# A change to a kernel

A Trainium2 kernel in Tile. Each change is traced through the code before it is run; then its result is given, and at the end why.

## The inputs

From the reference program:

~~~python
kernel_name = 'mk_adj_seq_d4_adj_256_b119c5'
~~~

The reference program's inputs, by name, type and shape:

~~~text
x: float32 [3327, 256]
adj: int32 [3327, 3327]
L0_gnn_Wt: float32 [64, 256]
L0_gnn_bt: float32 [64]
L0_gnn_Wa: float32 [1, 64]
L0_gnn_ba: float32 [1]
L0_gnn_Wp: float32 [256, 64]
L0_gnn_bp: float32 [256]
L0_gnn_gamma: float32 [256]
L0_gnn_beta: float32 [256]
L1_gnn_w_qkv: float32 [256, 768]
L1_gnn_w_proj: float32 [256, 256]
L1_gnn_b_proj: float32 [256]
L1_gnn_w1: float32 [256, 1024]
L1_gnn_b1: float32 [1024]
L1_gnn_w2: float32 [1024, 256]
L1_gnn_b2: float32 [256]
L1_gnn_g1: float32 [256]
L1_gnn_be1: float32 [256]
L1_gnn_g2: float32 [256]
L1_gnn_be2: float32 [256]
L2_gnn_w_qkv: float32 [256, 768]
L2_gnn_w_proj: float32 [256, 256]
L2_gnn_b_proj: float32 [256]
L2_gnn_w1: float32 [256, 1024]
L2_gnn_b1: float32 [1024]
L2_gnn_w2: float32 [1024, 256]
L2_gnn_b2: float32 [256]
L2_gnn_g1: float32 [256]
L2_gnn_be1: float32 [256]
L2_gnn_g2: float32 [256]
L2_gnn_be2: float32 [256]
L3_gnn_w_qkv: float32 [256, 768]
L3_gnn_w_proj: float32 [256, 256]
L3_gnn_b_proj: float32 [256]
L3_gnn_w1: float32 [256, 1024]
L3_gnn_b1: float32 [1024]
L3_gnn_w2: float32 [1024, 256]
L3_gnn_b2: float32 [256]
L3_gnn_g1: float32 [256]
L3_gnn_be1: float32 [256]
L3_gnn_g2: float32 [256]
L3_gnn_be2: float32 [256]
~~~

## The kernel

This version passes the check below. Parts that the changes do not touch are left out, as marked.

~~~python
from contextlib import ExitStack
import concourse.bass as bass
import concourse.tile as tile
from concourse import mybir
from concourse.masks import make_identity
from concourse._compat import with_exitstack
FP = mybir.dt.float32
BF = mybir.dt.bfloat16
I32 = mybir.dt.int32
AF = mybir.ActivationFunctionType
ALU = mybir.AluOpType
AX = mybir.AxisListType
PSUM = bass.MemoryType.PSUM
DRAM = bass.MemoryType.DRAM
P = 128
N = 3327
D = 256
HEADS = 8
HD = D // HEADS
FF = 1024
H0 = 64
# ... lines 22 to 26 left out
NB = (N + P - 1) // P
ROWS = [min(P, N - i * P) for i in range(NB)]
GROUPS = [list(range(g, min(g + 4, NB))) for g in range(0, NB, 4)]
SW = 1024
SCH = [(c, min(SW, N - c)) for c in range(0, N, SW)]
TB = 4
U32 = mybir.dt.uint32
CAPS = [40, 24, 22, 21, 20, 20, 19, 19, 18, 18, 17, 17, 17,
        16, 16, 15, 15, 15, 14, 14, 13, 13, 12, 12, 11, 10]
LMAX = CAPS[0]
NSEG = 16
SEG = NB * P // NSEG
# ... lines 39 to 46 left out
def general_path(ctx: ExitStack, tc: tile.TileContext, ins, out: bass.AP):
    nc = tc.nc
    const = ctx.enter_context(tc.tile_pool(name="const", bufs=1))
    dram = ctx.enter_context(tc.tile_pool(name="dram", bufs=1, space=DRAM))
    ps_big = ctx.enter_context(tc.tile_pool(name="ps_big", bufs=2, space=PSUM))
    ps_tr = ctx.enter_context(tc.tile_pool(name="ps_tr", bufs=2, space=PSUM))
    ps_acc = ctx.enter_context(tc.tile_pool(name="ps_acc", bufs=2, space=PSUM))
    small = ctx.enter_context(tc.tile_pool(name="small", bufs=4))
    ident = const.tile([P, P], FP, name="ident")
# ... lines 56 to 58 left out
    ones = const.tile([P, P], FP, name="ones")
# ... lines 60 to 62 left out
    x_sb = const.tile([P, NB, D], FP, name="x_sb")
# ... lines 64 to 71 left out
        mv = small.tile([P, 4, 2], FP, tag="mv", name=f"mv_{name}")
# ... lines 73 to 77 left out
    with tc.tile_pool(name="l0", bufs=1) as l0, tc.tile_pool(name="l0w", bufs=2) as l0w:
# ... lines 79 to 82 left out
        row = l0.tile([1, 3 * D + 2 * H0 + 1], FP, name="row")
        at = {}
# ... lines 85 to 92 left out
        wtT = l0.tile([P, 2, H0], FP, name="wtT")
        wpT = l0.tile([H0, D], FP, name="wpT")
        pt = ps_tr.tile([P, TB, P], FP, tag="tr", name="pt_w")
# ... lines 96 to 106 left out
        gam_b = over_partitions("gamma", D)
        bet_b = over_partitions("beta", D)
        wa_b = over_partitions("Wa", H0)
        ba_b = over_partitions("ba", 1)
        h_sb = l0.tile([P, NB, H0 + 1], FP, name="h_sb")
        nc.vector.memset(h_sb, 1.0)
        for blocks in GROUPS:
# ... lines 114 to 121 left out
            xT = l0w.tile([P, 2, 512], FP, tag="xT", name=f"xT_{g}")
# ... lines 123 to 129 left out
                nc.tensor.matmul(ps[:r, :H0], ones[0:1, :r], at["bt"], start=False, stop=True)
                nc.scalar.copy(h_sb[:r, i, :H0], ps[:r, :H0])
        ph = ps_acc.tile([P, D], FP, tag="acc", name="phsum")
# ... lines 133 to 149 left out
            a32 = l0w.tile([P, N], I32, tag="a32", name=f"a32_{i}")
            nc.sync.dma_start(a32[:r], ins["adj"][i * P:i * P + r, :])
            abf = l0w.tile([P, N], BF, tag="abf", name=f"abf_{i}")
# ... lines 153 to 208 left out
            nT = l0w.tile([H0, P], FP, tag="nT", name=f"nT_{i}")
# ... lines 210 to 212 left out
            nc.tensor.matmul(ps[:r], ones[0:1, :r], at["bp"], start=False, stop=True)
# ... lines 214 to 223 left out
    work = ctx.enter_context(tc.tile_pool(name="work", bufs=2))
# ... lines 225 to 241 left out
        pt = ps_tr.tile([P, TB, P], FP, tag="tr", name=f"ptc_{L}")
# ... lines 243 to 256 left out
        mv, rs = moments([x_sb[:, i, :] for i in blocks], f"{L}_{g}")
        pb = ps_big.tile([P, 2, 512], FP, tag="big", name=f"pn_{L}_{g}")
# ... lines 259 to 265 left out
        hT = work.tile([P, 2, 512], FP, tag="hT", name=f"hT_{L}_{g}")
# ... lines 267 to 285 left out
    class Block:
# ... lines 287 to 297 left out
            S = self.S[h] = scp.tile([P, N], FP, tag="S", name=f"S_{self.id}_{h}")
            part = small.tile([P, len(SCH)], FP, tag="part", name=f"part_{self.id}_{h}")
# ... lines 300 to 315 left out
        def values(self, h):
# ... lines 317 to 325 left out
            before = None
            for n, ks in enumerate(GROUPS):
                pt = ps_tr.tile([P, TB, P], FP, tag="tr", name=f"pt_{self.id}_{h}_{n}")
# ... lines 329 to 332 left out
                full = len([k for k in ks if ROWS[k] == P])
                for j0, j1, kr in ((0, full, P), (full, len(ks), ROWS[-1])):
                    if j1 > j0:
                        copy = nc.scalar.copy if n % 2 == 0 else nc.vector.tensor_copy
# ... lines 337 to 339 left out
                before = ks, sT
# ... lines 341 to 343 left out
        def rest(self):
            return [self.project, self.norm, self.up, self.down]
        def project(self):
            r, w = self.r, self.w
            some = small.tile([P, HEADS], FP, tag="some", name=f"some_{self.id}")
# ... lines 349 to 357 left out
            pt = ps_tr.tile([P, TB, P], FP, tag="tr", name=f"pto_{self.id}")
# ... lines 359 to 362 left out
            ps = ps_acc.tile([P, D], FP, tag="acc", name=f"ppr_{self.id}")
# ... lines 364 to 367 left out
            xi = x_sb[:r, self.i, :]
            nc.vector.tensor_add(xi, xi, ps[:r])
        def norm(self):
            r = self.r
            xi = x_sb[:, self.i, :]
            mv, rs = moments([xi], f"f{self.id}")
            xn = work.tile([P, D], FP, tag="xn", name=f"xf_{self.id}")
            nc.vector.tensor_scalar(xn, xi, mv[:, 0, 0:1], rs[:, 0:1], ALU.subtract, ALU.mult)
            pt = ps_tr.tile([P, TB, P], FP, tag="tr", name=f"ptf_{self.id}")
            for c in range(2):
                nc.tensor.transpose(pt[:, c, :r], xn[:r, c * P:(c + 1) * P], ident[:r, :r])
            self.fT = work.tile([P, 2, P], FP, tag="fT", name=f"fT_{self.id}")
            norm_T(self.fT, pt, self.w["g2"], self.w["be2"], r)
        def up(self):
            r, w = self.r, self.w
            pb = ps_big.tile([P, 2, 512], FP, tag="big", name=f"pu_{self.id}")
            pb = pb.rearrange("p a (b c) -> p (a b) c", c=P)
            for f in range(FF // P):
                for c in range(2):
                    nc.tensor.matmul(pb[:, f, :r], w["w1"][:, c, f * P:(f + 1) * P],
                                     self.fT[:, c, :r], start=(c == 0), stop=(c == 1))
            self.gT = work.tile([P, FF // P, P], FP, tag="gT", name=f"gT_{self.id}")
            for f in range(FF // P):
                nc.scalar.activation(self.gT[:, f, :r], pb[:, f, :r], AF.Gelu_apprx_tanh,
                                     bias=w["b1"][:, f:f + 1])
        def down(self):
            r, w, i = self.r, self.w, self.i
            ps = ps_acc.tile([P, D], FP, tag="acc", name=f"pd_{self.id}")
# ... lines 396 to 399 left out
            xi = x_sb[:r, i, :]
# ... lines 401 to 403 left out
    for L in LAYERS:
        w = load_weights(L)
        for blocks in GROUPS:
            qkv(L, w, blocks)
        late = []
        before = None
        for i in range(NB):
            b = Block(L, w, i)
            for h in range(HEADS):
                scores = b.scores(h)
                if before is not None:
                    pb, ph = before
# ... lines 416 to 421 left out
                    if ph == HEADS - 1:
                        late = pb.rest()
                for _ in scores:
                    pass
                before = (b, h)
        b, h = before
        for _ in b.values(h):
# ... lines 429 to 444 left out
def sparse_path(ctx, tc, ins, out, dram, flag):
    nc = tc.nc
    const = ctx.enter_context(tc.tile_pool(name="s_const", bufs=1))
    small = ctx.enter_context(tc.tile_pool(name="s_small", bufs=4))
    ident = const.tile([P, P], FP, name="s_ident")
# ... lines 450 to 452 left out
    ones = const.tile([P, P], FP, name="s_ones")
    nc.vector.memset(ones, 1.0)
    ones_bf = const.tile([P, P], BF, name="s_ones_bf")
    nc.vector.memset(ones_bf, 1.0)
    perm = const.tile([P, NB], I32, name="perm")
    rank = const.tile([P, NB], FP, name="rank")
# ... lines 459 to 479 left out
    class Norm:
        def __init__(self, n, name):
            self.n, self.name = n, name
            self.mv = small.tile([P, 4, 2], FP, tag="mv", name=f"mv_{name}")
        def stats(self, j, v):
            st = small.tile([P, 6], FP, tag="st", name=f"st_{self.name}_{j}")
            nc.vector.bn_stats(st, v)
            nc.vector.bn_aggr(self.mv[:, j, :], st)
        def scale(self):
            n = self.n
            self.rs = rsqrt(self.mv[:, :n, 1], n, self.name)
            self.nm = small.tile([P, 4], FP, tag="nm", name=f"nm_{self.name}")
            nc.vector.scalar_tensor_tensor(self.nm[:, :n], self.mv[:, :n, 0], -1.0, self.rs,
                                           ALU.mult, ALU.mult)
        def turn(self, j, v, work, pb):
            xn = work.tile([P, D], FP, tag="xn", name=f"xn_{self.name}_{j}")
            nc.scalar.activation(xn, v, AF.Identity, bias=self.nm[:, j:j + 1],
                                 scale=self.rs[:, j:j + 1])
            for c in range(2):
                nc.tensor.transpose(pb[c][:, j * P:(j + 1) * P], xn[:, c * P:(c + 1) * P], ident)
        def out(self, dst, pb, gain, shift):
            n = self.n * P
            for c in range(2):
                nc.scalar.activation(dst[:, c, :n], pb[c][:, :n], AF.Identity,
                                     bias=shift[:, c:c + 1], scale=gain[:, c:c + 1])
    def get(L, name):
        return ins[f"L{L}_gnn_{name}"]
    def gains(L, names, pool, ps, tag):
        cols = pool.tile([16, P], FP, tag="cols", name=f"cols{tag}_{L}")
        o, at = 0, {}
        for name in names:
            n = get(L, name).shape[0] // P
            nc.sync.dma_start(cols[o:o + n, :], get(L, name).rearrange("(c p) -> c p", p=P))
            at[name] = (o, n)
            o += n
        pt = ps(f"ptc{tag}_{L}")
        nc.tensor.transpose(pt[:, :o], cols[:o, :], ident[:o, :o])
        pv = pool.tile([P, 16], FP, tag="pv" + tag, name=f"pv{tag}_{L}")
        nc.scalar.copy(pv[:, :o], pt[:, :o])
        return {k: pv[:, a:a + n] for k, (a, n) in at.items()}
    def load_qkv(L, pool, ps):
        w = pool.tile([P, 2, 3 * D], FP, tag="w_qkv", name=f"s_w_qkv_{L}")
        nc.sync.dma_start(w, get(L, "w_qkv").rearrange("(c p) n -> p c n", p=P))
        return {"w_qkv": w, **gains(L, ("g1", "be1"), pool, ps, "a")}
    with tc.tile_pool(name="a", bufs=1) as a, tc.tile_pool(name="aw", bufs=2) as aw, \
            tc.tile_pool(name="a_tp", bufs=2, space=PSUM) as a_tp, \
            tc.tile_pool(name="a_ps", bufs=3, space=PSUM) as a_ps, \
            tc.tile_pool(name="a_acc", bufs=1, space=PSUM) as a_acc:
        def bank(name):
            return a_ps.tile([P, 512], FP, tag="bank", name=name)
        seg_i = a.tile([P, SEG], I32, name="seg_i")
        nc.gpsimd.iota(seg_i, pattern=[[1, SEG]], base=1, channel_multiplier=0)
        seg1 = a.tile([P, SEG], BF, name="seg1")
        nc.vector.tensor_copy(seg1, seg_i)
        rows_i = a.tile([P, NB], I32, name="rows_i")
        nc.gpsimd.iota(rows_i, pattern=[[P, NB]], base=0, channel_multiplier=1)
        off_i = a.tile([P, NSEG, 8], I32, name="off_i")
        nc.gpsimd.iota(off_i, pattern=[[SEG, NSEG], [0, 8]], base=0, channel_multiplier=0)
        off = a.tile([P, NSEG, 8], FP, name="off")
# ... lines 539 to 541 left out
        tri = a.tile([P, P], BF, name="tri")
        nc.vector.tensor_scalar(tri, tri_i, 0.0, None, ALU.is_gt)
# ... lines 544 to 549 left out
        part = a.tile([P, 1], FP, name="part")
        nc.vector.tensor_copy(part, part_i)
        x_sb = a.tile([P, NB, D], FP, name="s_x")
        nc.vector.memset(x_sb[96:P, NB - 1, :], 0.0)
        for i in range(NB):
            nc.gpsimd.indirect_dma_start(
                out=x_sb[:ROWS[i], i, :], out_offset=None, in_=ins["x"],
                in_offset=bass.IndirectOffsetOnAxis(ap=rows_i[:ROWS[i], i:i + 1].bitcast(U32), axis=0))
        wt_raw = a.tile([H0, D], FP, name="s_wt_raw")
# ... lines 559 to 568 stand in the diff
        zero = a.tile([1, KVW[1]], FP, name="zero")
        nc.vector.memset(zero, 0.0)
        nc.vector.memset(zero[:, 2 * D:2 * D + 1], float(N))
        nc.scalar.dma_start(kv[1][0:1, :], zero)
        nd = LMAX + 1
        deg = a.tile([P, NB], FP, name="deg")
        nc.vector.memset(deg, 0.0)
        lists = a.tile([P, NB, LMAX], FP, name="lists")
        OH = a.tile([P, NB, nd], BF, name="OH")
# ... lines 578 to 583 stand in the diff
            def load(self):
                i, r = self.i, self.r
# ... lines 586 to 596 stand in the diff
                    ks = list(range(k0, min(k0 + 7, NB)))
                    pt = a_tp.tile([P, 8, P], BF, tag="tp", name=f"s_ptb_{i}_{k0}")
# ... lines 599 to 612 stand in the diff
                nc.vector.scalar_tensor_tensor(tmp, cand, 0.0, off, ALU.is_gt, ALU.mult)
                nc.vector.tensor_add(tmp, cand, tmp)
                c2 = tmp.rearrange("p a b -> p (a b)")
                for k in range(0, LMAX, 8):
                    top = lists[:, i, k:k + 8]
                    nc.vector.max(out=top, in_=c2)
# ... lines 619 to 634 stand in the diff
                pb = bank(f"s_pb_row_{c0}")
# ... lines 636 to 700 stand in the diff
                self.g, self.blocks = g, GROUPS[g]
                self.n = len(self.blocks)
                self.pa = a_acc.tile([P, 512], FP, tag="av", name=f"s_pa_{g}")
                self.pc = a_acc.tile([P, 512], FP, tag="den", name=f"s_pc_{g}")
            def sums(self, half, aT):
                c0 = half * 2 * P
                for k in range(NB):
                    r = ROWS[k]
                    nc.tensor.matmul(self.pa[:, c0:c0 + 2 * P], S.hs[:r, k, :P], aT[:r, k, :],
# ... lines 710 to 719 stand in the diff
                self.sc = aw.tile([H0 + 1, 512], FP, tag="sc", bufs=1, name=f"s_sc_{g}")
                nc.scalar.copy(self.sa[:, :w], self.pa[:, :w])
                nc.scalar.copy(self.sc[:, :w], self.pc[:H0 + 1, :w])
            def back(self):
                g, n, b0 = self.g, self.n, self.blocks[0]
                pb = bank(f"s_pback_{g}").rearrange("p (b d) -> p b d", d=P)
                for j in range(n):
                    nc.tensor.matmul(pb[:, j, :H0 + 1], self.sc[:, j * P:(j + 1) * P],
                                     ident[:H0 + 1, :H0 + 1], start=True, stop=False)
                    nc.tensor.matmul(pb[:, j, :H0], self.sa[:, j * P:(j + 1) * P], S.fold,
                                     start=False, stop=True)
                self.acc = aw.tile([P, 4, H0 + 1], FP, tag="acc", bufs=1, name=f"s_acc_{g}")
                nc.scalar.copy(self.acc[:, :n, :], pb[:, :n, :H0 + 1])
            def soft(self):
                g, n, b0 = self.g, self.n, self.blocks[0]
                def sv(name):
                    t = aw.tile([P, 4], FP, tag="s_" + name, bufs=1, name=f"s_{name}_{g}")
                    return t[:, :n]
                sg = S.s[:, b0:b0 + n]
                dg = deg[:, b0:b0 + n]
                nc.vector.tensor_copy(dg, self.acc[:, :n, H0])
                top = sv("top")
                nc.vector.tensor_scalar(top, dg, float(LMAX), None, ALU.min)
# ... lines 743 to 757 stand in the diff
                nc.vector.tensor_scalar(ga, dg, 0.0, None, ALU.is_gt)
                nc.vector.tensor_scalar(fa, non, 0.0, None, ALU.is_gt)
                nc.vector.tensor_scalar(tt, ga, -NEG0, NEG0, ALU.mult, ALU.add)
                nc.vector.tensor_mul(m1, sg, ga)
                nc.vector.tensor_add(m1, m1, tt)
                nc.vector.tensor_scalar(tt, fa, -1.0, 1.0, ALU.mult, ALU.add)
                nc.vector.tensor_mul(m0, sg, tt)
                nc.vector.scalar_tensor_tensor(m0, fa, NEG0, m0, ALU.mult, ALU.add)
# ... lines 766 to 771 left out
            def mix(self):
                g, n, b0, acc = self.g, self.n, self.blocks[0], self.acc
                m1, m0, tt = self.m1, self.m0, self.tt
                z = aw.tile([P, 4], FP, tag="s_z", bufs=1, name=f"s_z_{g}")[:, :n]
                nc.vector.tensor_mul(z, deg[:, b0:b0 + n], m1)
# ... lines 777 to 782 left out
                nb = self.nb = aw.tile([P, 4, H0], FP, tag="nb", bufs=1, name=f"s_nb_{g}")[:, :n]
                t3 = aw.tile([P, 4, H0], FP, tag="t3", bufs=1, name=f"s_t3_{g}")[:, :n]
                nc.vector.tensor_sub(t3, S.hsum[:, None, :].to_broadcast(shape), acc[:, :n, :H0])
                nc.vector.tensor_mul(t3, t3, m0[:, :, None].to_broadcast(shape))
                nc.vector.tensor_mul(nb, acc[:, :n, :H0], m1[:, :, None].to_broadcast(shape))
                nc.vector.tensor_add(nb, nb, t3)
            def project(self):
                g, n = self.g, self.n
# ... lines 791 to 806 stand in the diff
                self.n0 = Norm(self.n, f"l0_{self.g}")
                for k, ps in enumerate(self.ps):
                    xg = x_sb[:, b0 + 2 * k:b0 + 2 * k + 2, :]
                    nc.vector.tensor_add(xg, xg, ps)
                for j, i in enumerate(self.blocks):
# ... lines 812 to 825 stand in the diff
            def turn1(self):
                g = self.g
                self.hT = aw.tile([P, 2, 512], FP, tag="hT", name=f"s_hT_{g}")
                pb = [bank(f"s_pn_{g}_{c}") for c in range(2)]
                for j, i in enumerate(self.blocks):
                    self.n1.turn(j, x_sb[:, i, :], aw, pb)
                self.n1.out(self.hT, pb, S.w1["g1"], S.w1["be1"])
            def qkv(self, j0):
                if j0 == 0:
                    self.ql = aw.tile([P, 4, D + LMAX], FP, tag="ql", name=f"ql_{self.g}")
                for j in range(j0, min(j0 + 2, self.n)):
                    i = self.blocks[j]
                    pk, pq = bank(f"s_pk_{i}"), bank(f"s_pq_{i}")
                    for ps, c0, c1 in ((pk, D, 3 * D), (pq, 0, D)):
                        for c in range(2):
                            nc.tensor.matmul(ps[:, :c1 - c0], self.hT[:, c, j * P:(j + 1) * P],
                                             S.w1["w_qkv"][:, c, c0:c1],
                                             start=(c == 0), stop=(c == 1))
                    kvr = aw.tile([P, 2 * D], FP, tag="kvr", name=f"s_kvr_{i}")
                    nc.scalar.copy(kvr, pk)
                    nc.scalar.mul(self.ql[:, j, :D], pq[:, :D], -HD ** -0.5)
                    nc.scalar.dma_start(kv[1][1 + i * P:1 + (i + 1) * P, :2 * D], kvr)
            def store(self):
                n, b0 = self.n, self.blocks[0]
                nc.vector.tensor_copy(self.ql[:, :n, D:].bitcast(I32), lists[:, b0:b0 + n, :])
                rows = t1[b0 * P:(b0 + n) * P, :].rearrange("(b p) c -> p b c", p=P)
                nc.scalar.dma_start(rows[:, :, :D], x_sb[:, b0:b0 + n, :])
# ... lines 853 to 866 stand in the diff
            c0 = i % 2 * P
# ... lines 868 to 895 stand in the diff
        nc.vector.tensor_copy(more[0][:, :nd - 1], before[:, 1:])
        cur = 0
        for sh in (1, 2, 4, 8, 16, 32):
            nc.vector.tensor_add(more[1 - cur][:, :nd], more[cur][:, :nd],
                                 more[cur][:, sh:sh + nd])
            cur = 1 - cur
        more = more[cur][:, :nd]
        t = aw.tile([P, NB, nd], FP, tag="v", name="t_more")
        nc.vector.tensor_mul(t, OH, more[:, None, :].to_broadcast([P, NB, nd]))
# ... lines 905 to 915 stand in the diff
        rank_b = rank[:, :, None].to_broadcast([P, NB, NB])
        nc.vector.tensor_tensor(hib, rank_b, lim[:, None, :].to_broadcast([P, NB, NB]), ALU.is_ge)
        hi = a.tile([P, NB], FP, name="hi")
        nc.vector.tensor_reduce(hi, hib, AX.X, ALU.add)
        lo = a.tile([P, NB], BF, name="lo")
# ... lines 921 to 927 stand in the diff
        ids = aw.tile([P, NB, 2, NB], BF, tag="abf", bufs=3, name="ids")
        nc.vector.tensor_tensor(hib, num[:, None, :NB].to_broadcast([P, NB, NB]),
                                hi[:, :, None].to_broadcast([P, NB, NB]), ALU.is_equal)
        nc.vector.tensor_mul(ids[:, :, 0, :], hib, num[:, :NB, None].to_broadcast([P, NB, NB]))
        nc.vector.tensor_scalar(ids[:, :, 1, :], hib, part, None, ALU.mult)
        pp = bank("pp_perm")
        for i in range(NB):
            nc.tensor.matmul(pp[:, :2 * NB], oh_lo[:, i, :],
                             ids[:, i, :, :].rearrange("p a b -> p (a b)"),
                             start=(i == 0), stop=(i == NB - 1))
        pf = a.tile([P, 2 * NB], FP, name="pf")
        nc.vector.tensor_copy(pf, pp[:, :2 * NB])
# ... lines 940 to 946 stand in the diff
        nc.vector.tensor_reduce(cnt, full, AX.X, ALU.add)
        bad = a.tile([P, NB], FP, name="bad")
        nc.vector.tensor_tensor(bad, deg, cnt, ALU.not_equal)
        worst = const.tile([P, 1 + nd], FP, name="worst")
        nc.vector.memset(worst, 0.0)
        nc.vector.tensor_reduce(worst[:, 0:1], bad, AX.X, ALU.add)
        first = [min([b for b in range(NB) if CAPS[b] <= d], default=NB) for d in range(nd)]
        top = a.tile([1, nd], FP, name="top")
        d = 0
        while d < nd:
            e = d
            while e < nd and first[e] == first[d]:
                e += 1
            nc.vector.memset(top[:, d:e], float(P * first[d]))
            d = e
        nc.vector.tensor_tensor(worst[0:1, 1:], more[0:1, :], top, ALU.is_gt)
        nc.vector.tensor_scalar(worst[0:1, 1:2], before[0:1, 0:1], 1.0, None, ALU.is_gt)
    big = ctx.enter_context(tc.tile_pool(name="b1", bufs=1))
    wts = ctx.enter_context(tc.tile_pool(name="b_wts", bufs=1))
    ring = ctx.enter_context(tc.tile_pool(name="b_ring", bufs=NBUF))
    work = ctx.enter_context(tc.tile_pool(name="b_work", bufs=2))
# ... lines 968 to 975 left out
    pads = big.tile([P, sum(CAPS)], BF, name="pads")
# ... lines 977 to 979 left out
    bias3 = big.tile([96, 2, D], BF, name="bias3")
    nc.vector.memset(bias3, 0.0)
    def bank(name):
        return ps_b.tile([P, 512], FP, tag="b", name=name)
    def ybank(name):
        return ps_y.tile([P, 512], FP, tag="y", name=name)
    def load_rest(L):
        w = gains(L, ("g2", "be2", "b1", "b2"), wts, bank, "b")
        for name, c, n in (("w_proj", 2, D), ("w1", 2, FF), ("w2", 8, D)):
# ... lines 989 to 991 left out
        part3 = work.tile([P, 2 * D], FP, tag="kvr", name=f"s_part_{L}")[:96, :D].bitcast(BF)
        row = room[:96, :]
        nc.vector.memset(row, 0.0)
        for p in (0, 32, 64):
            for k, name in enumerate(("b_proj", "b2")):
                nc.sync.dma_start(row[p:p + 1, k * D:(k + 1) * D], get(L, name)[None, :])
        for p in (0, 32, 64):
            nc.vector.tensor_copy(part3, row)
            nc.vector.tensor_copy(bias3[p:p + 1, :, :].rearrange("p a b -> p (a b)"),
                                  part3[p:p + 1, :])
            if p < 64:
                nc.vector.tensor_sub(row, row, part3)
# ... lines 1004 to 1008 left out
    ORDER = [b for k in range(NB // 2) for b in (NB - 1 - k, k + 1)][:NB - 1] + [0]
    CHUNK, at = {}, 0
    for n in [CB - 1] + [CB] * ((NB - CB - 2) // CB) + [2, 1]:
        for b in ORDER[at:at + n]:
# ... lines 1013 to 1016 left out
    class Layer:
# ... lines 1018 to 1082 left out
        def values(self, b, s0):
# ... lines 1084 to 1095 left out
            for s in range(0, n, 2):
                m = min(2, n - s) * D
                nc.tensor.matmul(self.po[b][:, :m], ident, vw[:, s * D:s * D + m],
                                 start=(s0 + s == 0), stop=(s0 + s + 2 >= S),
                                 skip_group_check=True)
# ... lines 1101 to 1103 left out
        def block(self, b):
# ... lines 1105 to 1110 left out
            def copy():
                c["o"] = work.tile([P, D], FP, tag="o", name=f"o_{L}_{b}")
                nc.scalar.copy(c["o"], self.po[b][:, :D])
            def fold():
                nc.vector.tensor_add(c["o"], c["o"], self.po[b][:, D:])
            def turn():
                for k in range(2):
                    nc.tensor.transpose(self.po[b][:, k * P:(k + 1) * P],
                                        c["o"][:, k * P:(k + 1) * P], ident)
# ... lines 1120 to 1122 left out
            def project():
                ps = self.po[b][:, D:]
# ... lines 1125 to 1128 left out
            def add():
                nc.vector.tensor_add(x, x, self.po.pop(b)[:, D:])
                n2.stats(chunk.index(b), x)
                if b == chunk[-1]:
                    self.long += self.chunk(chunk, n2)
                    at = ORDER.index(b) + 1
                    turns = sum(len(slots[i]) for i in ORDER[at:at + CB])
                    turns = 5 if at == NB - 1 else turns - 2
                    self.rate = sum(cost for cost, _ in self.long) / max(turns, 1)
            return [lambda: None, copy, lambda: None, fold, turn, copy_T, project, lambda: None, add]
        def chunk(self, blocks, n2):
            L, w, nxt = self.L, self.w, self.nxt
            n = len(blocks) * P
            b0 = blocks[0]
# ... lines 1143 to 1147 left out
            def turns(key, tag):
                def turn(j):
                    if j == 0:
                        c[tag] = [ybank(f"p{tag}_{L}_{b0}_{k}") for k in range(2)]
                    c[key].turn(j, x[j], work, c[tag])
                return [both(*(lambda j=j: turn(j) for j in js[k:k + 2])) for k in js[::2]]
            def cols(tag):
                return one.tile([P, 2, CB * P], FP, tag="hT", name=f"{tag}T_{L}_{b0}")
# ... lines 1156 to 1163 left out
            def gelu(f):
                g = c["gT", f] = work.tile([P, CB * P], FP, tag="gT", bufs=4,
                                           name=f"gT_{L}_{b0}_{f}")
                nc.scalar.activation(g[:, :n], c.pop(("pu", f))[:, :n], AF.Gelu_apprx_tanh,
                                     bias=w["b1"][:, f:f + 1])
            def down(f):
# ... lines 1170 to 1172 left out
                last = f == FF // P - 1
# ... lines 1174 to 1182 left out
                    nc.tensor.matmul(c["py"][e][:, :n], w["w2"][:, f, e * P:(e + 1) * P],
                                     g[:, :n], start=(f == 0), stop=last)
            def shift():
                c["yT"] = cols("y")
                for e in range(2):
                    nc.scalar.activation(c["yT"][:, e, :n], c["py"][e][:, :n], AF.Identity,
                                         bias=w["b2"][:, e:e + 1])
# ... lines 1190 to 1195 left out
            def add(j):
                k = j % 2 * D
                nc.vector.tensor_add(x[j], x[j], c["pd", j // 2 * 2][:, k:k + D])
                if nxt is not None:
                    if j == 0:
                        c["n1"] = Norm(len(blocks), f"n{L}_{b0}")
                    c["n1"].stats(j, x[j])
            def qkv(j):
                b = blocks[j]
                room = bank if j % 2 else ybank
                pk, pq = c["pk", j], c["pq", j] = room(f"pk_{L}_{b}"), room(f"pq_{L}_{b}")
                for ps, c0, c1 in ((pk, D, 3 * D), (pq, 0, D)):
                    for e in range(2):
                        nc.tensor.matmul(ps[:, :c1 - c0], c["hT"][:, e, j * P:(j + 1) * P],
                                         nxt["w_qkv"][:, e, c0:c1], start=(e == 0), stop=(e == 1))
# ... lines 1211 to 1216 left out
            def store(j):
                b = blocks[j]
                r = ROWS[b]
                nc.gpsimd.indirect_dma_start(
                    out=out, in_=t2[:r, b, :D], in_offset=None,
                    out_offset=bass.IndirectOffsetOnAxis(ap=perm[:r, b:b + 1].bitcast(U32), axis=0))
# ... lines 1223 to 1254 left out
        def some(self):
            if self.short:
                self.short.pop(0)()
            self.credit = min(self.credit + self.rate, 8.0)
            while self.long and self.credit > 0:
                cost, step = self.long.pop(0)
                self.credit -= cost
                step()
            if self.short:
                self.short.pop(0)()
# ... lines 1265 to 1320 left out
    arrays, ins = {}, {}
# ... lines 1322 to 1324 left out
        ins[name] = nc.dram_tensor(f"in_{name}_dram", a.shape, _mybir.dt.from_np(a.dtype), kind="ExternalInput").ap()
# ... lines 1326 to 1330 left out
~~~

## The check

Each version is built for the chip and then run in the instruction-level simulator with its race detector on. The run must end, and the outputs must be finite and agree with the reference within bounds. A version can fail by a data race, a semaphore race, a deadlock, NaN or inf, wrong values, a read of memory that it has not written, or a refusal by the build. The simulator fills memory that was never written with NaN and refuses most reads of bytes that still belong to an earlier tile. Tile gives a tile its slot at its first write; tiles of one tag take their slots in the order in which the code first writes them, while other ready work may be reordered; a deadlock over slots is found when the kernel is built.

## Change 1, to the kernel above

~~~diff
--- before.py
+++ after.py
@@ -559,10 +559,10 @@
         nc.sync.dma_start(wt_raw, ins["L0_gnn_Wt"])
         wp_raw = a.tile([P, 2, H0], FP, name="s_wp_raw")
         nc.sync.dma_start(wp_raw, ins["L0_gnn_Wp"].rearrange("(c p) h -> p c h", p=P))
-        nrow = 3 * D + 2 * H0 + 1
+        nrow = 2 * D + 2 * H0 + 1
         row = a.tile([1, nrow], FP, name="s_row")
         o = 0
-        for name, n in (("gamma", D), ("beta", D), ("bp", D), ("bt", H0), ("Wa", H0), ("ba", 1)):
+        for name, n in (("gamma", D), ("beta", D), ("bt", H0), ("Wa", H0), ("ba", 1)):
             src = ins[f"L0_gnn_{name}"]
             nc.sync.dma_start(row[:, o:o + n], src if len(src.shape) == 2 else src[None, :])
             o += n
@@ -578,6 +578,10 @@
         rest_tri = a.tile([P, P], BF, name="rest_tri")
         nc.vector.tensor_sub(rest_tri, ones_bf, tri)
         places = a_acc.tile([P, 512], FP, tag="places", name="places")
+        none = a.tile([P, 4 * nd], BF, name="none")
+        nc.vector.memset(none, 0.0)
+        nc.tensor.matmul(places[:, :4 * nd], ones_bf, none, start=True, stop=True,
+                         skip_group_check=True)
         class Block:
             def __init__(self, i):
                 self.i, self.r = i, ROWS[i]
@@ -586,11 +590,14 @@
                 a32 = aw.tile([P, N], I32, tag="a32", bufs=3, name=f"s_a32_{i}")
                 for p0, p1 in (((0, P),) if r == P else ((0, r // 16 * 16), (r // 16 * 16, r))):
                     nc.sync.dma_start(a32[p0:p1], ins["adj"][i * P + p0:i * P + p1, :])
+                self.a32 = a32
+            def sign(self):
+                i, r = self.i, self.r
                 self.abf = aw.tile([P, PADDED], BF, tag="abf", bufs=3, name=f"s_abf_{i}")
-                nc.gpsimd.memset(self.abf[:, N:], 0.0)
+                (nc.vector if i < 3 else nc.gpsimd).memset(self.abf[:, N:], 0.0)
                 if r < P:
                     nc.gpsimd.memset(self.abf[96:P, :], 0.0)
-                nc.scalar.sign(self.abf[:r, :N], a32[:r])
+                nc.scalar.sign(self.abf[:r, :N], self.a32[:r])
             def turn(self, aT):
                 i = self.i
                 for k0 in range(0, NB, 7):
@@ -599,14 +606,15 @@
                     for m, k in enumerate(ks):
                         nc.tensor.transpose(pt[:, m, :], self.abf[:, k * P:(k + 1) * P], ident_bf)
                     nc.scalar.copy(aT[:, k0:k0 + len(ks), :], pt[:, :len(ks), :])
-            def candidates(self):
+            def candidates(self, part=None):
                 i = self.i
-                v = aw.tile([P, NSEG, SEG], BF, tag="v", name=f"s_v_{i}")
-                nc.vector.tensor_mul(v, self.abf.rearrange("p (s c) -> p s c", c=SEG),
-                                     seg1[:, None, :].to_broadcast([P, NSEG, SEG]))
-                self.cand = aw.tile([P, NSEG, 8], FP, tag="cand", name=f"cand_{i}")
-                for s in range(NSEG):
-                    nc.vector.max(out=self.cand[:, s, :], in_=v[:, s, :])
+                if not part:
+                    v = self.v = aw.tile([P, NSEG, SEG], BF, tag="v", name=f"s_v_{i}")
+                    nc.vector.tensor_mul(v, self.abf.rearrange("p (s c) -> p s c", c=SEG),
+                                         seg1[:, None, :].to_broadcast([P, NSEG, SEG]))
+                    self.cand = aw.tile([P, NSEG, 8], FP, tag="cand", name=f"cand_{i}")
+                for s in range(NSEG) if part is None else range(part * 4, part * 4 + 4):
+                    nc.vector.max(out=self.cand[:, s, :], in_=self.v[:, s, :])
             def list(self):
                 i, cand = self.i, self.cand
                 tmp = aw.tile([P, NSEG, 8], FP, tag="ctmp", name=f"ctmp_{i}")
@@ -619,16 +627,19 @@
                     if k + 8 < LMAX:
                         nc.vector.match_replace(out=c2, in_to_replace=top, in_values=c2,
                                                 imm_value=0.0)
-        def setup():
-            wtT = a.tile([P, 2, H0], FP, name="s_wtT")
-            S.wpT = a.tile([H0, D], FP, name="s_wpT")
+        def weights0():
+            S.wtT = a.tile([P, 2, H0], FP, name="s_wtT")
+            S.wpT = a.tile([H0 + 1, D], FP, name="s_wpT")
+            nc.sync.dma_start(S.wpT[H0:, :], ins["L0_gnn_bp"][None, :])
+            S.nT = a.tile([H0 + 1, 512], FP, name="s_nT")
+            nc.vector.memset(S.nT[H0:, :], 1.0)
             pt, pt2 = bank("s_pt_w"), bank("s_pt_w2")
             for c in range(2):
                 nc.tensor.transpose(pt[:, c * H0:(c + 1) * H0], wt_raw[:, c * P:(c + 1) * P],
                                     ident[:H0, :H0])
                 nc.tensor.transpose(pt2[:H0, c * P:(c + 1) * P], wp_raw[:, c, :], ident)
-            nc.vector.tensor_copy(wtT, pt[:, :2 * H0].rearrange("p (c h) -> p c h", c=2))
-            nc.vector.tensor_copy(S.wpT, pt2[:H0, :D])
+            nc.scalar.copy(S.wtT, pt[:, :2 * H0].rearrange("p (c h) -> p c h", c=2))
+            nc.scalar.copy(S.wpT[:H0], pt2[:H0, :D])
             brow = a.tile([P, nrow], FP, name="s_brow")
             for c0 in range(0, nrow, 512):
                 cw = min(512, nrow - c0)
@@ -636,65 +647,63 @@
                 nc.tensor.matmul(pb[:, :cw], ones[0:1, :], row[:, c0:c0 + cw],
                                  start=True, stop=True)
                 nc.scalar.copy(brow[:, c0:c0 + cw], pb[:, :cw])
-            S.gam_b, S.bet_b, S.bp_b = (brow[:, k * D:(k + 1) * D] for k in range(3))
-            bt_b = brow[:, 3 * D:3 * D + H0]
-            wa_b = brow[:, 3 * D + H0:3 * D + 2 * H0]
-            ba_b = brow[:, nrow - 1:nrow]
-            h_sb = aw.tile([P, NB, H0], FP, tag="abf", bufs=3, name="s_h")
-            nc.vector.memset(h_sb[96:P, NB - 1, :], 0.0)
-            turned = {}
-            def x_turn(g):
-                blocks = GROUPS[g]
-                xT = aw.tile([P, 2, 512], FP, tag="hT", name=f"s_xT_{g}")
+            S.gam_b, S.bet_b = (brow[:, k * D:(k + 1) * D] for k in range(2))
+            S.bt_b = brow[:, 2 * D:2 * D + H0]
+            S.wa_b = brow[:, 2 * D + H0:2 * D + 2 * H0]
+            S.ba_b = brow[:, nrow - 1:nrow]
+            S.h = aw.tile([P, NB, H0], FP, tag="a32", bufs=3, name="s_h")
+            nc.vector.memset(S.h[96:P, NB - 1, :], 0.0)
+        turned = {}
+        def x_turn(g):
+            blocks = GROUPS[g]
+            xT = aw.tile([P, 2, 512], FP, tag="hT", name=f"s_xT_{g}")
+            for c in range(2):
+                pb = bank(f"s_px_{g}_{c}")
+                for j, i in enumerate(blocks):
+                    nc.tensor.transpose(pb[:, j * P:(j + 1) * P],
+                                        x_sb[:, i, c * P:(c + 1) * P], ident)
+                nc.scalar.copy(xT[:, c, :len(blocks) * P], pb[:, :len(blocks) * P])
+            turned[g] = xT
+        def h_of(g):
+            blocks, xT = GROUPS[g], turned.pop(g)
+            ph = bank(f"s_ph_{g}").rearrange("p (b h) -> p b h", h=H0)
+            for j, i in enumerate(blocks):
                 for c in range(2):
-                    pb = bank(f"s_px_{g}_{c}")
-                    for j, i in enumerate(blocks):
-                        nc.tensor.transpose(pb[:, j * P:(j + 1) * P],
-                                            x_sb[:, i, c * P:(c + 1) * P], ident)
-                    (nc.vector.tensor_copy if c else nc.scalar.copy)(
-                        xT[:, c, :len(blocks) * P], pb[:, :len(blocks) * P])
-                turned[g] = xT
-            def h_of(g):
-                blocks, xT = GROUPS[g], turned.pop(g)
-                ph = bank(f"s_ph_{g}").rearrange("p (b h) -> p b h", h=H0)
-                for j, i in enumerate(blocks):
-                    for c in range(2):
-                        nc.tensor.matmul(ph[:, j, :], xT[:, c, j * P:(j + 1) * P],
-                                         wtT[:, c, :], start=(c == 0), stop=(c == 1))
-                full = [j for j, i in enumerate(blocks) if ROWS[i] == P]
-                for j0, j1, r in ((0, len(full), P), (len(full), len(blocks), ROWS[-1])):
-                    if j1 > j0:
-                        i0 = blocks[j0]
-                        nc.vector.tensor_add(
-                            h_sb[:r, i0:i0 + j1 - j0, :], ph[:r, j0:j1, :],
-                            bt_b[:r, None, :].to_broadcast([r, j1 - j0, H0]))
-            for g in range(len(GROUPS)):
-                x_turn(g)
-                if g:
-                    h_of(g - 1)
-            h_of(len(GROUPS) - 1)
+                    nc.tensor.matmul(ph[:, j, :], xT[:, c, j * P:(j + 1) * P],
+                                     S.wtT[:, c, :], start=(c == 0), stop=(c == 1))
+            full = [j for j, i in enumerate(blocks) if ROWS[i] == P]
+            for j0, j1, r in ((0, len(full), P), (len(full), len(blocks), ROWS[-1])):
+                if j1 > j0:
+                    i0 = blocks[j0]
+                    nc.vector.tensor_add(
+                        S.h[:r, i0:i0 + j1 - j0, :], ph[:r, j0:j1, :],
+                        S.bt_b[:r, None, :].to_broadcast([r, j1 - j0, H0]))
+        def split_h():
+            h = S.h
             hs = S.hs = a.tile([P, NB, 3 * H0 + 1], BF, name="s_hs")
             nc.vector.memset(hs[:, :, 3 * H0:], 1.0)
             rest = aw.tile([P, NB, H0], FP, tag="v", name="s_h_rest")
-            nc.vector.tensor_copy(hs[:, :, :H0], h_sb)
-            nc.vector.tensor_sub(rest, h_sb, hs[:, :, :H0])
+            nc.vector.tensor_copy(hs[:, :, :H0], h)
+            nc.vector.tensor_sub(rest, h, hs[:, :, :H0])
             nc.vector.tensor_copy(hs[:, :, H0:2 * H0], rest)
             nc.vector.tensor_sub(rest, rest, hs[:, :, H0:2 * H0])
             nc.vector.tensor_copy(hs[:, :, 2 * H0:3 * H0], rest)
+        def of_h():
             S.fold = a.tile([P, H0], FP, name="s_fold")
             nc.vector.tensor_copy(S.fold, ident[:, :H0])
             nc.vector.tensor_add(S.fold, S.fold, ident[:, H0:])
             ph = bank("s_phsum")
             for i in range(NB):
                 r = ROWS[i]
-                nc.tensor.matmul(ph[:, :H0], ones[:r, :], h_sb[:r, i, :],
+                nc.tensor.matmul(ph[:, :H0], ones[:r, :], S.h[:r, i, :],
                                  start=(i == 0), stop=(i == NB - 1))
             S.hsum = a.tile([P, H0], FP, name="s_hsum")
             nc.scalar.copy(S.hsum, ph[:, :H0])
-            nc.vector.tensor_mul(rest, h_sb, wa_b[:, None, :].to_broadcast([P, NB, H0]))
+            t = aw.tile([P, NB, H0], FP, tag="v", name="s_h_wa")
+            nc.vector.tensor_mul(t, S.h, S.wa_b[:, None, :].to_broadcast([P, NB, H0]))
             s = S.s = a.tile([P, NB], FP, name="s_s")
-            nc.vector.tensor_reduce(s, rest, AX.X, ALU.add)
-            nc.vector.tensor_scalar(s, s, ba_b, None, ALU.add)
+            nc.vector.tensor_reduce(s, t, AX.X, ALU.add)
+            nc.vector.tensor_scalar(s, s, S.ba_b, None, ALU.add)
             nc.vector.scalar_tensor_tensor(s, s, 0.2, s, ALU.mult, ALU.max)
         class Group:
             def __init__(self, g):
@@ -710,10 +719,6 @@
                                      start=(k == 0), stop=(k == NB - 1))
                     nc.tensor.matmul(self.pc[:H0 + 1, c0:c0 + 2 * P], S.hs[:r, k, P:], aT[:r, k, :],
                                      start=(k == 0), stop=(k == NB - 1))
-            def steps(self):
-                return [self.copy, self.back, self.soft, self.mix, self.project, self.add,
-                        self.norm, self.norm1, self.turn1, lambda: self.qkv(0),
-                        lambda: self.qkv(2), self.store]
             def copy(self):
                 g, w = self.g, self.n * P
                 self.sa = aw.tile([P, 512], FP, tag="sa", bufs=1, name=f"s_sa_{g}")
@@ -743,15 +748,22 @@
                 nc.vector.tensor_tensor(OH[:, b0:b0 + n, :],
                                         num[:, None, :nd].to_broadcast([P, n, nd]),
                                         top[:, :, None].to_broadcast([P, n, nd]), ALU.is_equal)
+                at = places[:, :4 * nd].rearrange("p (b k) -> p b k", k=nd)
                 for j in range(n):
                     i = b0 + j
-                    nc.tensor.matmul(places[:, :nd], tri, OH[:, i, :], start=(i == 0), stop=True,
-                                     skip_group_check=True)
-                    t = aw.tile([P, nd], FP, tag="place", name=f"place_{i}")
-                    nc.vector.tensor_mul(t, places[:, :nd], OH[:, i, :])
-                    nc.vector.tensor_reduce(rank[:, i:i + 1], t, AX.X, ALU.add)
-                    nc.tensor.matmul(places[:, :nd], rest_tri, OH[:, i, :], start=False, stop=True,
-                                     skip_group_check=True)
+                    add = [(tri, i)] + [(ones_bf, k) for k in range(b0, i)]
+                    if g:
+                        add += [(rest_tri, i - 4)] + [(ones_bf, k) for k in range(i - 3, b0)]
+                    for lhsT, m in add:
+                        nc.tensor.matmul(at[:, j, :], lhsT, OH[:, m, :], start=False, stop=True,
+                                         skip_group_check=True)
+                t = aw.tile([P, 4, nd], FP, tag="place", bufs=1, name=f"place_{g}")[:, :n]
+                nc.vector.tensor_mul(t, at[:, :n, :], OH[:, b0:b0 + n, :])
+                nc.vector.tensor_reduce(rank[:, b0:b0 + n], t, AX.X, ALU.add)
+                if b0 + n == NB:
+                    nc.tensor.matmul(at[:, n - 1, :], rest_tri, OH[:, NB - 1, :], start=False,
+                                     stop=True, skip_group_check=True)
+                    S.all = at[:, n - 1, :]
                 non, ga, fa, m1, m0, tt, mx = (
                     sv(k) for k in ("non", "ga", "fa", "m1", "m0", "tt", "mx"))
                 nc.vector.tensor_scalar(non, dg, -1.0, float(N), ALU.mult, ALU.add)
@@ -791,16 +803,13 @@
                 pt = bank(f"s_ptn_{g}")
                 for j in range(n):
                     nc.tensor.transpose(pt[:H0, j * P:(j + 1) * P], self.nb[:, j, :], ident)
-                nT = aw.tile([H0, 512], FP, tag="nT", bufs=1, name=f"s_nT_{g}")
-                nc.scalar.copy(nT[:, :n * P], pt[:H0, :n * P])
+                nc.scalar.copy(S.nT[:H0, :n * P], pt[:H0, :n * P])
                 self.ps = []
                 for j0 in range(0, n, 2):
                     ps = bank(f"s_pp_{g}_{j0}").rearrange("p (b d) -> p b d", d=D)
                     for j in range(2):
-                        nc.tensor.matmul(ps[:, j, :], ones[0:1, :], row[:, 2 * D:3 * D],
-                                         start=True, stop=False)
-                        nc.tensor.matmul(ps[:, j, :], nT[:, (j0 + j) * P:(j0 + j + 1) * P], S.wpT,
-                                         start=False, stop=True)
+                        nc.tensor.matmul(ps[:, j, :], S.nT[:, (j0 + j) * P:(j0 + j + 1) * P], S.wpT,
+                                         start=True, stop=True)
                     self.ps.append(ps)
             def add(self):
                 b0 = self.blocks[0]
@@ -812,14 +821,16 @@
                     self.n0.stats(j, x_sb[:, i, :])
                 self.n0.scale()
             def norm(self):
-                self.n1 = Norm(self.n, f"q1_{self.g}")
                 for j, i in enumerate(self.blocks):
                     xi = x_sb[:, i, :]
-                    nc.vector.scalar_tensor_tensor(xi, xi, self.n0.mv[:, j, 0:1], S.gam_b,
-                                                   ALU.subtract, ALU.mult)
-                    nc.vector.scalar_tensor_tensor(xi, xi, self.n0.rs[:, j:j + 1], S.bet_b,
-                                                   ALU.mult, ALU.add)
+                    nc.scalar.activation(xi, xi, AF.Identity, bias=self.n0.nm[:, j:j + 1],
+                                         scale=self.n0.rs[:, j:j + 1])
             def norm1(self):
+                n, b0 = self.n, self.blocks[0]
+                xg = x_sb[:, b0:b0 + n, :]
+                nc.vector.tensor_mul(xg, xg, S.gam_b[:, None, :].to_broadcast([P, n, D]))
+                nc.vector.tensor_add(xg, xg, S.bet_b[:, None, :].to_broadcast([P, n, D]))
+                self.n1 = Norm(n, f"q1_{self.g}")
                 for j, i in enumerate(self.blocks):
                     self.n1.stats(j, x_sb[:, i, :])
                 self.n1.scale()
@@ -853,14 +864,9 @@
                 nc.scalar.dma_start(rows[:, :, D:], self.ql[:, :n, :])
         class S:
             pass
-        late = []
         groups = [Group(g) for g in range(len(GROUPS))]
         blk = [Block(i) for i in range(NB)]
         pairs = {}
-        def some(n):
-            for _ in range(n):
-                if late:
-                    late.pop(0)()
         def turn(i):
             if i % 2 == 0:
                 pairs[i // 2] = aw.tile([P, NB, 2 * P], BF, tag="aT", name=f"s_aT_{i}")
@@ -868,28 +874,86 @@
             blk[i].turn(pairs[i // 2][:, :, c0:c0 + P])
         def sums(i):
             groups[i // 4].sums(i % 4 // 2, pairs.pop(i // 2))
-            if i % 4 == 3 or i == NB - 1:
-                late.extend(groups[i // 4].steps())
-        blk[0].load()
-        for i in range(NB):
-            if i + 1 < NB:
-                blk[i + 1].load()
+        for i in range(3):
+            blk[i].load()
+        for i in range(3):
+            blk[i].sign()
             turn(i)
-            if i == 0:
-                S.w1 = load_qkv(1, a, bank)
-                setup()
-            elif i % 2 == 0:
-                sums(i - 1)
-            k = 1 if i < NB - 2 else 2
-            some(k)
+        for i in range(2):
             blk[i].candidates()
-            some(k)
             blk[i].list()
-            some(k)
-        sums(NB - 1)
-        some(3)
+        S.w1 = load_qkv(1, a, bank)
+        weights0()
+        blk[3].load()
+        blk[3].sign()
+        pieces = [lambda i=i, k=k: blk[i].candidates(k) if k < 4 else blk[i].list()
+                  for i in (2, 3) for k in range(5)]
+        NG = len(GROUPS)
+        for g in range(NG):
+            x_turn(g)
+            if g:
+                h_of(g - 1)
+            if g == 2:
+                turn(3)
+            if g == 4:
+                blk[4].load()
+                blk[4].sign()
+            for _ in range(2 if g > 3 else 1):
+                pieces.pop(0)()
+        h_of(NG - 1)
+        split_h()
+        sums(1)
+        of_h()
+        turn(4)
+        sums(3)
+        groups[0].copy()
+        blk[5].load()
+        blk[5].sign()
+        turn(5)
+        sums(5)
+        names = ("copy", "back", "soft", "mix", "project", "add", "norm", "norm1", "turn1",
+                 "qkv0", "qkv2", "store")
+        plan = [[] for _ in range(2 * NB)]
+        for g in reversed(range(NG)):
+            at = dict(zip(names, (0, 1, 3, 4, 5, 6, 7, 8, 9, 10, 11, 12)))
+            first = 8 * g + 4
+            if g == 0:
+                first = 8
+                at["copy"] = -9
+                at["back"] = 0
+            elif g == NG - 2:
+                at.update(norm=6, norm1=7, turn1=7, qkv0=99, qkv2=99, store=99)
+            elif g == NG - 1:
+                first = 2 * NB - 4
+                at.update(soft=2, mix=3, project=3, add=99, norm=99, norm1=99, turn1=99, qkv0=99,
+                          qkv2=99, store=99)
+            for name in names:
+                k = first + at[name]
+                if 0 <= k < 2 * NB:
+                    plan[k].append((g, name))
+        def step(g, name):
+            G = groups[g]
+            G.qkv(int(name[3:])) if name[:3] == "qkv" else getattr(G, name)()
+        for i in range(4, NB):
+            if i + 2 < NB:
+                blk[i + 2].load()
+                blk[i + 2].sign()
+            for s in plan[2 * i]:
+                step(*s)
+            blk[i].candidates()
+            if i + 2 < NB:
+                turn(i + 2)
+                if i % 2 or i + 2 == NB - 1:
+                    sums(i + 2)
+            for s in plan[2 * i + 1]:
+                step(*s)
+            blk[i].list()
+        last = groups[-2:]
+        last[0].qkv(0)
+        last[0].qkv(2)
+        last[0].store()
         before = a.tile([P, nd], FP, name="before")
-        nc.vector.tensor_copy(before, places[:, :nd])
+        nc.vector.tensor_copy(before, S.all)
         more = [a.tile([P, nd + 32], FP, name=f"more{k}") for k in range(2)]
         for m in more:
             nc.vector.memset(m, 0.0)
@@ -905,11 +969,11 @@
         r2 = a.tile([P, NB], FP, name="r2")
         nc.vector.tensor_reduce(r2, t, AX.X, ALU.add)
         nc.vector.tensor_add(rank, rank, r2)
-        some(2)
         wide = a.tile([P, NB, KVW[1] - 2 * D], FP, name="wide")
         nc.vector.tensor_copy(wide, rank[:, :, None].to_broadcast(list(wide.shape)))
         nc.scalar.dma_start(kv[1][1:, 2 * D:].rearrange("(b p) c -> p b c", p=P), wide)
-        some(1)
+        last[1].add()
+        last[1].norm()
         hib = aw.tile([P, NB, NB], BF, tag="abf", bufs=3, name="hib")
         lim = a.tile([P, NB], FP, name="lim")
         nc.vector.tensor_scalar(lim, num[:, :NB], 1.0, float(P), ALU.add, ALU.mult)
@@ -921,7 +985,10 @@
         nc.vector.scalar_tensor_tensor(lo, hi, -float(P), rank, ALU.mult, ALU.add)
         num_bf = a.tile([P, P], BF, name="num_bf")
         nc.vector.tensor_copy(num_bf, num)
-        some(1)
+        last[1].norm1()
+        last[1].turn1()
+        last[1].qkv(0)
+        last[1].store()
         oh_lo = aw.tile([P, NB, P], BF, tag="v", name="oh_lo")
         nc.vector.tensor_tensor(oh_lo, num_bf[:, None, :].to_broadcast([P, NB, P]),
                                 lo[:, :, None].to_broadcast([P, NB, P]), ALU.is_equal)
@@ -940,7 +1007,6 @@
         nc.vector.scalar_tensor_tensor(pf[:, :NB], pf[:, :NB], float(P), pf[:, NB:],
                                        ALU.mult, ALU.add)
         nc.vector.tensor_copy(perm, pf[:, :NB])
-        some(len(late))
         full = aw.tile([P, NB, LMAX], FP, tag="v", name="full")
         nc.vector.tensor_scalar(full, lists, 0.0, None, ALU.is_gt)
         cnt = a.tile([P, NB], FP, name="cnt")
~~~

### Trace

Step 1. Hunks in order.
- Row: `nrow` 897→641; "bp" leaves the list.
- Places: new tile `none`; one matmul zeroes 4*nd columns of `places`.
- `load` is split into `load` and `sign`; the pad memset moves to vector for i<3.
- `candidates` gets parts of four segments.
- `setup` becomes `weights0`, `x_turn`, `h_of`, `split_h` and `of_h`. `S.wpT` and `S.nT` get 65 rows; `S.h` moves from tag "abf" to "a32".
- `steps` is removed.
- `soft`: four places columns per group, `place` bufs=1, `S.all`.
- `project`: bias through row 64.
- `norm`/`norm1`: ScalarE normalises, then gain and shift per group.
- Driver: a static `plan` replaces `late`/`some`; the tail calls `last[...]`.

Step 2. Row offsets. The order gamma, beta, bt, Wa, ba gives 0, 256, 512, 576, 640. `S.bt_b = brow[:, 2 * D:2 * D + H0]` is 512:576, `S.wa_b` is 576:640 and `S.ba_b` is column 640. All agree. `project`, which read the old bp columns of `row`, is rewritten.

Step 3. Does the new places sum give the same counts? nd = 41, so 164 columns fit one bank. `start=True` with zeros writes 0 and sets the written bits on those columns over all quadrants; no later matmul there has start=True. The Trainium skill's PSUM page says matmuls without the flag then add.
- g=0, i=2, j=2: tri·OH[2] + ones·OH[0] + ones·OH[1]. This is the exclusive prefix.
- g=1, i=5, j=1: the column holds the prefix for block 1; rest_tri·OH[1] completes block 1, ones on k=2,3 (range(2,4)), then ones on 4 and tri on 5. Correct.
- g=6, b0=24, i=25, j=1: column of block 21; rest_tri·OH[21], ones on 22, 23, ones on 24, tri on 25. Correct.
- At the end rest_tri·OH[25] gives the total in `at[:, n - 1, :]`, and `before` copies `S.all`.

OH blocks b0 to b0+n-1 are written by the `is_equal` just above, and older ones by earlier `soft` calls, provided groups run `soft` in order (step 8). Counts stay below 3328, exact in fp32. The DVE multiply has one PSUM input, which is legal.

Step 4. Are the parts of `candidates` complete? `if not part` is true for None and 0, so v and cand are made once. Parts 0..3 cover segments 0-3 up to 12-15. `pieces` has 10 entries; the loop pops 1+1+1+1+2+2+2 = 10 over NG = 7. Block 2 ends with `list` at g=4 and block 3 at g=6. No leftover, no empty pop.

Step 5. Tags "a32" and "abf", three slots each.
- a32: 0, 1, 2, then `S.h` (after sign 0), a32_3, a32_4 at g==4, and a32_5 after `of_h()`. `S.h` is last read in `of_h`, which precedes `blk[5].load()`. `S.h` takes 6656 B within a 13308 B slot.
- abf: abf_3 needs abf_0, whose `turn(0)` and `candidates()` are past. abf_4 needs abf_1, also past. abf_5 needs abf_2, whose parts ended at g=3. In the main loop sign(i+2) needs abf_(i-1), turned and listed earlier. At i=4 that is abf_3, turned at g==2.

No tile waits on later code.

Step 6. Tag "aT", default two slots. Pair 0 (turns 0, 1), pair 1 (turns 2, 3). `sums(1)` pops pair 0 before `turn(4)`; `sums(3)` pops pair 1; then `turn(5)`, `sums(5)`. Loop: i=4 turns 6; i=5 turns 7 and sums 7; i=23 turns 25 and sums 25. Thirteen pairs, each summed after both halves are turned. `S.hs` is written by `split_h` before `sums(1)`.

Step 7. Tags "av"/"den", one slot. Group 0 is copied explicitly between `sums(3)` and `sums(5)`; its plan copy is at k = 8-9 = -1, dropped. Group g≥1 ends sums at i = 4g+1, copies at k = 8g+4 (i = 4g+2), and the next group's first sum is at i = 4g+3. Group 6: `sums(25)` at i=23, copy at k=48 (i=24). Closed.

Step 8. The plan in numbers.
- Group 0: back 8, soft 11, mix 12, project 13, add 14, norm 15, norm1 16, turn1 17, qkv 18 and 19, store 20.
- Group 1: copy 12, back 13, soft 15, mix 16, project 17, add 18, through store 24.
- Group 5: copy 44, back 45, soft 47, mix 48, project 49, add and norm 50, norm1 and turn1 51.
- Group 6: copy 48, back 49, soft 50, mix 51, project 51; the rest in the tail.

`soft` is ordered. Single-slot tiles: acc_1 at 13 follows mix_0 at 12; acc_6 at 49 follows mix_5 at 48. The s_* tiles of soft_6 at 50 follow mix_5, and nb_6 at 51 follows project_5 at 49. Lists for store_0 (i=10) were made by i=3; store_5 comes after the loop.

Step 9. Tag "bank", three slots: can it lock? At k=17 reversed order puts group 1's project first. It holds two banks until add_1 at 18. Then turn1_0 wants two banks; `pb[1]` must wait for add_1. Does add_1 wait on turn1_0? It reads `self.ps` and group 1's x blocks, needs no bank, and runs on DVE. What stands before it on DVE is `blk[8].list()`, which needs nothing from turn1_0. So add_1 frees a bank and the transpose goes on; this costs a stall, not a cycle. At k=51 project_6 (n=2) keeps one bank and turn1_5 takes two; qkv then uses two while ps_6 waits for `last[1].add()`. This also resolves.

Step 10. `S.nT` and `S.wpT`. Row 64 of `S.nT` is `nc.vector.memset(S.nT[H0:, :], 1.0)`, a start on a quadrant edge; row 64 of `S.wpT` comes by DMA, rows 0-63 by `nc.scalar.copy`. Both matmul operands span 65 partitions from 0. Each project rewrites rows 0-63 of the columns it reads, and Tile orders that write after the previous group's reads. Result: nb·Wp + bp, as before.

Step 11. Norm. `nm = -mean*rs` is set in `scale()`, called in `add`. Identity gives x·rs + nm; then times gamma plus beta, the same function as the old two instructions. Groups address `x_sb[:, b0:b0 + n, :]`; n=2 for group 6. The broadcasts have shape [P, n, D]. ScalarE writing in place element by element is an ordinary activation.

Step 12. `S.h` contents. The memset of [96:128, 25] precedes `h_of(6)`, which writes 127 rows, so row 127 stays 0. All 26 blocks are written before `split_h`. `S.fold`, `S.hsum` and `S.s` are set in `of_h`, before the first back, mix and soft.

Step 13. Space. `none` adds 328 B and place 328 B; row and brow each lose 1024 B; nT only moves pools. No growth. PSUM keeps 2+3+3 banks.

Step 14. Tail. `last[0]` runs qkv(0), qkv(2), store; `last[1]` runs add, norm, norm1, turn1, qkv(0), store. Every group gets every step once. No printed call to `some` on the removed list remains.

Step 15. Weighing. No fault was met. The riskiest access is turn1_0's second bank, closed by `nc.vector.tensor_add(xg, xg, ps)` in add_1, which needs no slot. Next is the running places sum, closed by the zero matmul with start=True. `rsqrt` is left out and is taken unchanged. The forecast is a pass.

Verdict before the run: it passes the check (chance of passing: 87 in 100).

### Result

The version passed the check. It also gave the right result on a Trainium2 chip.

## Why change 1 passed

A near version was refused by the build:

~~~text
ValueError: Not enough space for pool "aw" with 130.71875 kb per partition, max_allocated=0 in MemoryType.SB. There was 128.625 kb per partition left
  Pool allocated at kernel.py:524
  line 1390, in kernel: kernel_body(tc, ins, out)
~~~

From that version to this one:

~~~diff
--- before.py
+++ after.py
@@ -579,4 +579,8 @@
         nc.vector.tensor_sub(rest_tri, ones_bf, tri)
         places = a_acc.tile([P, 512], FP, tag="places", name="places")
+        none = a.tile([P, 4 * nd], BF, name="none")
+        nc.vector.memset(none, 0.0)
+        nc.tensor.matmul(places[:, :4 * nd], ones_bf, none, start=True, stop=True,
+                         skip_group_check=True)
         class Block:
             def __init__(self, i):
@@ -648,5 +652,5 @@
             S.wa_b = brow[:, 2 * D + H0:2 * D + 2 * H0]
             S.ba_b = brow[:, nrow - 1:nrow]
-            S.h = a.tile([P, NB, H0], FP, name="s_h")
+            S.h = aw.tile([P, NB, H0], FP, tag="a32", bufs=3, name="s_h")
             nc.vector.memset(S.h[96:P, NB - 1, :], 0.0)
         turned = {}
@@ -751,7 +755,7 @@
                     if g:
                         add += [(rest_tri, i - 4)] + [(ones_bf, k) for k in range(i - 3, b0)]
-                    for k, (lhsT, m) in enumerate(add):
-                        nc.tensor.matmul(at[:, j, :], lhsT, OH[:, m, :], start=(g == 0 and k == 0),
-                                         stop=True, skip_group_check=True)
+                    for lhsT, m in add:
+                        nc.tensor.matmul(at[:, j, :], lhsT, OH[:, m, :], start=False, stop=True,
+                                         skip_group_check=True)
                 t = aw.tile([P, 4, nd], FP, tag="place", bufs=1, name=f"place_{g}")[:, :n]
                 nc.vector.tensor_mul(t, at[:, :n, :], OH[:, b0:b0 + n, :])
~~~

Space in pool "aw" is the narrow place. The message gives 130.71875 kb asked against 128.625 kb left, so the near version was 2.09375 KiB (2144 B) short. There, `S.h = a.tile([P, NB, H0], FP, name="s_h")` took its own 26·64·4 = 6656 B in pool `a`. The passing line, `S.h = aw.tile(... tag="a32", bufs=3 ...)`, borrows a 13308 B slot of `a32`, so "aw" does not grow. The new `none` costs 328 B. The net gain of 6328 B leaves about 4184 B, padding aside. Borrowing is safe because `S.h` keeps its slot until its last read, in `of_h`.

The near version held a second fault, not run because the build stopped first. With `start=(g == 0 and k == 0)`, each of the four columns in group 0 starts anew. By the PSUM page of the Trainium skill a start clears the written bits of the whole bank on the written quadrants. Columns 0 to 2 would lose their bits, and group 1's first matmul there would overwrite the prefix. The passing version has one start, on zeros over `places[:, :4 * nd]`, and `start=False` afterwards.

The trace in hindsight. The forecast was right. Step 13 decides the space question ("No growth") and step 5 the borrowed slot, with 6656 B inside 13308 B; step 3 closes the accumulation through the single start.

Step 14 is false: "Every group gets every step once". Group 6 never gets `qkv(2)`; its plan entry is 99 and the tail calls only `last[1].qkv(0)`. With n = 2 its loop would be empty, so nothing is lost.

Step 15 put the second bank of turn1_0 first among the risks; the build accepting the kernel settles that doubt. `rsqrt` rested on left-out lines, as the trace said. The chip run also gave the right result.

To carry over. When a rewrite moves a tile out of a shared tag into a bufs=1 pool, add up the pool in bytes. When several running sums share a PSUM bank on the same quadrants, check that at most one start comes, ahead of them all.
